# A change to a kernel

A Trainium2 kernel in raw Bass. Each change is traced through the code before it is run; then its result is given, and at the end why.

## The kernel

This version passes the check below. Parts that the changes do not touch are left out, as marked.

~~~python
from contextlib import ExitStack
import concourse.bass as bass
from concourse import mybir
ALU = mybir.AluOpType
ACT = mybir.ActivationFunctionType
AX = mybir.AxisListType
F32 = mybir.dt.float32
F16 = mybir.dt.float16
I32 = mybir.dt.int32
U32 = mybir.dt.uint32
P = 128
B, L, D = 4, 2048, 512
# ... lines 13 to 342 left out
                    pe.wait_ge(wmod_loaded[k], 16)
                for c in range(KC):
                    for k in range(2):
                        last = pe.matmul(mm[k][32 * k:32 * k + B, :], con["c_silu"][:, c, :], wmod[:, c, k * D:(k + 1) * D],
                                         start=c == 0, stop=c == KC - 1)
                last.then_inc(mod_ready, 1)
                pe.wait_ge(consts_ready, 1)
                turn(0, range(0, 2))
                pe.wait_ge(mod_done, 2)
                for s in range(2):
                    lanes = slice(32 * s, 32 * s + B)
                    for c in range(KC):
                        last = pe.transpose((pst, nps)[s][:, c * B:(c + 1) * B], mods[lanes, c * P:(c + 1) * P], con["ident"][lanes, lanes])
                last.then_inc(modT_ready, 1)
                turn(0, range(2, KC))
                pe.wait_ge(proj_lo, 1)
                for n in range(BLOCKS):
                    if n == 0:
                        query(0, 0)
                        turn(1, range(0, 2))
                        query(0, 1)
                        turn(1, range(2, KC))
                    else:
                        if n + 1 < BLOCKS:
                            turn(n + 1, range(0, 2))
                        query(n, 0)
                        if n + 1 < BLOCKS:
                            turn(n + 1, range(2, KC))
                        query(n, 1)
                    if n >= 2:
                        turn_norms(n - 2)
                    query(n, 2)
                    query(n, 3)
                for n in (BLOCKS - 2, BLOCKS - 1):
                    turn_norms(n)
def queries_of(t):
    return min(P, NQ - t * P)
def fetch_queries(pool, scratch, con, early, h):
    q_rows = scratch["q"].rearrange("b l (h r) -> (b l h) r", r=HD)
    u = h % 2
    need(pool, early["q_cut"], h - 1)
    for t in range(QT):
        n = queries_of(t)
        pool.indirect_dma_start(early["q_sel"][u][0:n, t, :], None, q_rows,
                                bass.IndirectOffsetOnAxis(ap=con["chosen"][0:n, t, h:h + 1], axis=0))\
            .then_inc(early["q_in"][u], 16)
def cut_queries(pool, early, h):
    u = h % 2
    sel, split = early["q_sel"][u], early["q_split"][u]
    pool.wait_ge(early["q_in"][u], (h // 2 + 1) * 16 * QT)
    need(pool, early["q_turned"], h - 1)
    pool.tensor_copy(split[:, :, 0:2 * HD].rearrange("p t (k r) -> p t k r", k=2),
                     sel[:, :, :].unsqueeze(2).to_broadcast([P, QT, 2, HD])).then_inc(early["q_high"], 1)
    pool.wait_ge(early["q_high"], h + 1)
    pool.tensor_tensor(split[:, :, 2 * HD:3 * HD], sel[:, :, :], split[:, :, 0:HD], ALU.subtract).then_inc(early["q_cut"], 1)
def bridge_views(early):
    k_max = [t[0:KROWS, 0:L // 2].bitcast(F16) for t in early["bridge"]]
    k_exp = [t[0:KROWS + 2, L // 2:L].bitcast(F16) for t in early["bridge"]]
    v_tok = [t[:, L:L + TILES * VCOLS].rearrange("p (t r) -> p t r", r=VCOLS) for t in early["bridge"]]
    return k_max, k_exp, v_tok
def keys_values(nc, keep, io, scratch, con, proj, h_hi, h_lo, early, ahead):
    BLOCKS = B * L // N
    PER_B = L // N
    ORDER = [BLOCKS - 2, BLOCKS - 1] + list(range(BLOCKS - 2))
    GROUPS = 2 * KC
    BITS = 31
    W = L // 2
    LOW = 32
    LOW_BITS = 5
    HIGH = -(-NQ // LOW)
    PARTS = 8
    QH = BH // PARTS
    SLOTS = HIGH * LOW
    CHOOSE = GROUPS + 4
    MODS = GROUPS
    RANK = 5 * GROUPS + 4
    MARK = 6 * GROUPS + 5
    SUM_AT = {MARK + 2 * p + 3 - p % 2: p for p in range(PARTS)}
    LIST = MARK + 25
    WARM = 11 * GROUPS + 4
# ... lines 423 to 429 stand in the diff
    LOAD_IN = {{3: 2, ONE_BANK: 11, ONE_BANK + 1: 14}.get(k, HALF_OF[k - 2] + 1): k for k in range(2, UNITS)}
    STEPS_AT = {}
    for k, half in HALF_OF.items():
        for step in range(8):
            STEPS_AT.setdefault(half * KC - KC + step if k in SLOW else half * KC + step // 2, []).append((k, step))
    with ExitStack() as stack:
        m = Memory(nc, stack)
        k32 = m.sb("k32", [P, KC, N], F32)
        k_hi = m.sb("k_hi", [P, KC, N], F16)
        k_lo = m.sb("k_lo", [P, KC, N], F16)
        v32 = m.sb("v32", [P, H, TB, VCOLS], F32)
        zeros = m.sb("zeros", [P, D], F32)
        spare = m.sb("t_spare", [P, 3 * W], F32)
        bv = early["bv"]
        bk = m.sb("bk", [P, KC], F32)
        mods = m.sb("mods2", [P, D], F32)
        sgn = m.sb("sgn", [P, D], F32)
        mag = m.sb("mag", [P, D], F32)
        raw = m.sb("raw", [P, D], F32)
        work = early["bridge"]
        f_src = [m.sb("f_src", [P, FF], F32), spare[:, 0:FF], m.sb("t_r", [P, W], F32)]
        f_amax, f_scale, f_inv = (m.sb(f"f_{k}", [P, FF // BLK], F32) for k in ("amax", "scale", "inv"))
        f_mg = m.sb("f_magic", [P, FF], F32)
        f_quant = m.sb("f_quant", [P, FF], F32)
        f_rows = [m.sb(f"f_row_{k}", [P, FF], F16) for k in ("hi", "lo")]
        f_hi, f_lo = ([m.sb(f"f_{k}", [P, FC, P], F16),
                       spare[:, FF + at:FF + at + FF // 2].bitcast(F16).rearrange("p (c n) -> p c n", n=P)]
                      for k, at in (("hi", 0), ("lo", FF // 2)))
        nrm, a, e = (spare[:, k * W:(k + 1) * W] for k in range(3))
        r = f_src[2]
        ones = m.sb("t_ones", [P, W], F32)
        pair = m.sb("t_pair", [P, P], F16)
        shift = m.sb("t_shift", [P, P], F32)
        best = m.sb("t_best", [P, 1], I32)
        trial = m.sb("t_trial", [P, 1], I32)
        count = m.sb("t_count", [P, 1], F16)
        enough = m.sb("t_enough", [P, 1], I32)
        left = m.sb("t_left", [P, 1], F32)
        slotT = m.sb("l_slotT", [P, TILES, BH], F32)
        high_i = m.sb("l_high_i", [P, TILES, BH], I32)
        low_i = m.sb("l_low_i", [P, TILES, BH], I32)
        high = m.sb("l_high", [P, PARTS, TILES, QH], F16)
        low = m.sb("l_low", [P, PARTS, TILES, QH], F16)
        row_i = m.sb("l_row_i", [P, TILES, QH], I32)
        row = m.sb("l_row", [P, TILES, QH], F16)
        base_i = m.sb("l_base_i", [P, BH], I32)
        base = m.sb("l_base", [P, BH], F32)
        row_at = [m.sb(f"l_row_at{u}", [P, TILES, HIGH, QH], F16) for u in range(2)]
        low_at = [w[:, :].bitcast(F16).rearrange("p (c q t h) -> p c q t h", c=LOW, q=2, t=TILES) for w in work]
        k_max, k_exp, v_tok = bridge_views(early)
        top4 = m.sb("top4", [P, QT - 1, 4], F32)
        exp_try = m.sb("exp_try", [P, 1], F32)
        blocks_of = m.sb("l_blocks", [HIGH * QH, PARTS, QH, LOW], F16)
        lists = m.sb("l_lists", [BH, SLOTS], F16)
        mm = [m.ps(f"mm{k}", [P, D]) for k in range(4)]
        c_ps = m.ps("c_ps", [P, N])
        g_ps = [m.ps(f"g_ps{k}", [P, N]) for k in range(2)]
        bias_loaded, ones_set, zeros_set = keep.sem("bias_loaded"), keep.sem("ones_set"), keep.sem("zeros_set")
        h_in = keep.sems("h_in", 2)
        k_ready, v_ready, k_done, v_done = keep.sem("k_ready"), keep.sem("v_ready"), keep.sem("k_done"), keep.sem("v_done")
        khi_done, klo_done, k_stored, v_stored = (keep.sem("khi_done"), keep.sem("klo_done"), keep.sem("k_stored"),
                                                  keep.sem("v_stored"))
        wmod_in, mod2_ready, mod2_step, mod2_done, mod_stored = (
            keep.sems("wmod_in", 2), keep.sem("mod2_ready"), keep.sem("mod2_step"), keep.sem("mod2_done"), keep.sem("mod_stored"))
        f_loaded, f_step, f_read, f_done = keep.sems("f_loaded", 2), keep.sem("f_step"), keep.sem("f_read"), keep.sem("f_done")
        f_turned, fhi_done, flo_done, f_stored = (keep.sem("f_turned"), keep.sem("fhi_done"), keep.sem("flo_done"),
                                                  keep.sems("f_stored", 2))
        nrm_loaded, pairs_set = keep.sem("nrm_loaded"), keep.sem("pairs_set")
        tried, counted, summed_up, settled = keep.sem("tried"), keep.sem("counted"), keep.sem("summed_up"), keep.sem("settled")
        pick_step, offset_ready, slot_done, slot_turned = (keep.sem("pick_step"), keep.sem("offset_ready"),
                                                           keep.sem("slot_done"), keep.sem("slot_turned"))
        rows_set, list_step, marked, high_set = keep.sem("l_rows_set"), keep.sem("l_step"), keep.sem("l_marked"), keep.sem("l_high_set")
        summed, taken, list_moved, list_in, list_turned = (keep.sem("l_summed"), keep.sem("l_taken"), keep.sem("l_moved"),
                                                           keep.sem("l_in"), keep.sem("l_turned"))
        warm_taken, warm_copied, warm_scored, warm_max = (keep.sem("warm_taken"), keep.sem("warm_copied"), keep.sem("warm_scored"),
                                                          keep.sem("warm_max"))
        warm_gathered, warm_top, warm_rows, ones_of_k = (keep.sem("warm_gathered"), keep.sem("warm_top"), keep.sem("warm_rows"),
                                                         keep.sem("ones_of_k"))
        (wk_hi, wk_lo), (wv_hi, wv_lo) = proj[1:3]
        o_blocks = scratch["o"].rearrange("b (j t p) d -> (b j) p t d", t=TB, p=P)
# ... lines 510 to 534 left out
        def unit_at(s, g):
            return UNIT_IN.get((s * GROUPS + g) // KC)
        def last_unit(s, g):
            return UNIT_IN.get((s * GROUPS + g) // KC - 1)
        def turned_unit(s, g):
            return UNIT_IN.get((s * GROUPS + g) // KC - 2)
        with nc.Block() as block:
            @block.sync
            def _(sp):
# ... lines 544 to 561 left out
                def store_unit(i):
                    u = buffer_of(i)
                    sp.wait_ge(f_turned, 32 * (i + 1))
                    for part, t in ((0, f_hi[u]), (1, f_lo[u])):
                        if is_down(i):
                            sp.dma_start(scratch["dn"][part].rearrange("p c (r n) -> r p c n", n=P)[i - GATE_UNITS],
                                         t[:, :, :]).then_inc(f_stored[u], 16)
                        else:
                            for w in range(2):
                                sp.dma_start(scratch["gu"][part, w].rearrange("p c (r n) -> r p c n", n=P)[i],
                                             t[:, w * KC:(w + 1) * KC, :]).then_inc(f_stored[u], 16)
                def next_unit(s, g):
                    i = LOAD_IN.get((s * GROUPS + g) // KC)
                    if i is not None:
                        load_unit(i)
                def done_unit(s, g):
                    if turned_unit(s, g) is not None:
                        store_unit(turned_unit(s, g))
                    if last_unit(s, g) is not None:
                        turn_unit(last_unit(s, g))
                def store_keys(s):
                    b, j = divmod(ORDER[s], PER_B)
                    sp.wait_ge(klo_done, s + 1)
                    for part, t in ((0, k_hi), (1, k_lo)):
                        sp.dma_start(scratch["k"][part, b].rearrange("(c p) l -> p c l", p=P)[:, :, j * N:(j + 1) * N],
                                     t[:, :, :]).then_inc(k_stored, 16)
                def store_values(s):
                    b, j = divmod(ORDER[s], PER_B)
                    sp.wait_ge(v_done, s * TB + 2 * TB)
                    sp.dma_start(scratch["v"][b].rearrange("h p t r -> p h t r")[:, :, j * TB:(j + 1) * TB, :],
                                 v32[:, :, :, :]).then_inc(v_stored, 16)
                def load_h(s):
                    sp.wait_ge(v_ready, (s - 1) * TB)
                    for part, t in ((0, h_hi[s % 2]), (1, h_lo[s % 2])):
                        sp.dma_start(t[:, :, :], scratch["h"][part, ORDER[s]]).then_inc(h_in[s % 2], 16)
                load_unit(0)
                sp.dma_start(bk[:, :], io["bk"]).then_inc(bias_loaded, 16)
                sp.dma_start(bv[:, :], io["bv"].unsqueeze(0).to_broadcast([P, D])).then_inc(bias_loaded, 16)
                for k in range(2):
                    sp.dma_start(nrm[k * BH:(k + 1) * BH, :], scratch["nrm"].rearrange("b h l -> (b h) l")[:, k * W:(k + 1) * W])\
                      .then_inc(nrm_loaded, 16)
                load_unit(1)
                for k in range(2):
                    at = 2 * (k + 1) * D
                    sp.dma_start(work[k][:, :].rearrange("p (k n) -> p k n", k=KC),
                                 io["wmod"].rearrange("(k p) n -> p k n", p=P)[:, :, at:at + 2 * D]).then_inc(wmod_in[k], 16)
                sp.wait_ge(zeros_set, 1)
                def load_key_rows(tiles, sems, h):
                    for k, part in enumerate((0, 1, 0)):
                        sp.dma_start(tiles[h][k * HD:(k + 1) * HD, :], scratch["k"][part, 0, h * HD:(h + 1) * HD, :]).then_inc(sems[h], 16)
                for s in range(BLOCKS):
                    next_unit(s, 0)
                    if 1 <= s < BLOCKS - 1:
                        load_h(s + 1)
                    if s == 11:
                        sp.wait_ge(k_stored, 32 * s)
                        load_key_rows(k_max, early["km_in"], 0)
                    if s == 13:
                        load_key_rows(k_exp, early["ke_in"], 0)
                    if s == 14:
                        load_key_rows(k_max, early["km_in"], 1)
                    if s == 14:
                        sp.wait_ge(v_stored, 16 * (s - 1))
                        sp.dma_start(v_tok[0][:, :, :], scratch["v"][0, 0]).then_inc(early["v_in"][0], 16)
                    if s >= 1:
                        store_values(s - 1)
                    next_unit(s, KC)
                    if 1 <= s < 1 + PER_B:
                        sp.dma_start(o_blocks[s - 1], zeros[:, :].unsqueeze(1).to_broadcast([P, TB, D]))\
                          .then_inc(con["o_zeroed"], 16)
                    if s * GROUPS < max(SUM_AT) <= (s + 1) * GROUPS:
                        sp.wait_ge(taken, PARTS)
                        for h in range(QH):
                            sp.dma_start(list_blocks[h], blocks_of[h:HIGH * QH:QH, :, h, :]).then_inc(list_moved, 16)
                        sp.wait_ge(list_moved, 16 * QH)
                        sp.dma_start(lists[:, :], scratch["list"]).then_inc(list_in, 16)
                    done_unit(s, 0)
                    store_keys(s)
                    if s == 3:
                        sp.wait_ge(mod2_done, 4)
                        for n in range(4):
                            sp.dma_start(scratch["mod"][:, 2 + n, :], mods[32 * n:32 * n + B, :]).then_inc(mod_stored, 16)
                    done_unit(s, KC)
                store_unit(UNITS - 1)
                store_values(BLOCKS - 1)
                sp.wait_ge(k_stored, 32 * BLOCKS)
                sp.wait_ge(v_stored, 16 * BLOCKS)
                sp.wait_ge(mod_stored, 16 * 4)
                for u in range(2):
                    sp.wait_ge(f_stored[u], 16 * stores_through(max(k for k in range(UNITS) if buffer_of(k) == u)))
            @block.gpsimd
            def _(pool):
                pool.iota(row_i[:, :, :], pattern=[[P, TILES], [0, QH]], base=0, channel_multiplier=1).then_inc(rows_set, 1)
                for b in range(B):
                    pool.iota(base_i[:, b * H:(b + 1) * H], pattern=[[1, H]], base=b * L * H, channel_multiplier=0)\
                        .then_inc(rows_set, 1)
                def scale_unit(i):
                    n = columns(i)
                    pool.wait_ge(f_read, i + 1)
                    pool.tensor_tensor(blocks(f_quant[:, 0:n]), blocks(f_quant[:, 0:n]), per_block(f_scale[:, 0:n // BLK], n // BLK),
                                       ALU.mult).then_inc(f_done, 1)
                for u in range(2):
                    pool.memset(early["q_sel"][u][:, :, :], 0.0).then_inc(early["q_zero"], 1)
                for s in range(BLOCKS):
                    if unit_at(s, 0) is not None:
                        scale_unit(unit_at(s, 0))
                    if s == 10:
                        pool.wait_ge(early["q_zero"], 2)
                        pool.wait_ge(early["listed"], 2)
                    if 10 <= s < 13:
                        fetch_queries(pool, scratch, con, early, s - 10)
                    pool.wait_ge(khi_done, s + 1)
                    pool.tensor_tensor(k_lo[:, :, :], k32[:, :, :], k_hi[:, :, :], ALU.subtract).then_inc(klo_done, 1)
                    if unit_at(s, KC) is not None:
                        scale_unit(unit_at(s, KC))
                    if 10 <= s < 13:
                        cut_queries(pool, early, s - 10)
            @block.vector
            def _(ve):
                def quantise(i, step):
                    n = columns(i)
                    nb = n // BLK
                    src, mg = source_of(i)[:, 0:n], f_mg[:, 0:n]
                    amax, scale, inv = f_amax[:, 0:nb], f_scale[:, 0:nb], f_inv[:, 0:nb]
                    if step == 0:
                        ve.wait_ge(f_loaded[i % 2], 16 * loads_through(i))
                    else:
                        ve.wait_ge(f_step, i * F_STEPS + step)
                    if step == 0:
                        ve.tensor_reduce(amax, blocks(src), AX.X, ALU.max, apply_absolute_value=True).then_inc(f_step, 1)
                    elif step == 1:
                        need(ve, f_done, i)
                        ve.tensor_scalar(scale, amax, 1.0 / 6.0, 1e-12, ALU.mult, ALU.max).then_inc(f_step, 1)
                    elif step == 2:
                        ve.reciprocal(inv, scale).then_inc(f_step, 1)
                    elif step == 3:
                        ve.scalar_tensor_tensor(out=blocks(src), in0=blocks(src), scalar=TIE_DOWN,
                                                in1=per_block(inv, nb), op0=ALU.mult, op1=ALU.mult).then_inc(f_step, 1)
                    elif step == 4:
                        ve.tensor_scalar(mg.bitcast(I32), src.bitcast(I32), EXP_BITS, None, ALU.bitwise_and).then_inc(f_step, 1)
                    elif step == 5:
                        ve.tensor_scalar(mg, mg, 1.0, ROUND, ALU.max, ALU.mult).then_inc(f_step, 1)
                    elif step == 6:
                        ve.tensor_tensor(src, src, mg, ALU.add).then_inc(f_step, 1)
                    else:
                        need(ve, flo_done, i)
                        ve.tensor_tensor(f_quant[:, 0:n], src, mg, ALU.subtract).then_inc(f_read, 1)
                def low_of_unit(i):
                    n = columns(i)
                    ve.wait_ge(fhi_done, i + 1)
                    ve.scalar_tensor_tensor(out=f_rows[1][:, 0:n], in0=f_quant[:, 0:n], scalar=F_UP, in1=f_rows[0][:, 0:n],
                                            op0=ALU.mult, op1=ALU.subtract).then_inc(flo_done, 1)
                def take_mod(n):
                    if n == 0:
                        ve.wait_ge(mod2_ready, 1)
                    lanes = slice(32 * n, 32 * n + B)
                    src, out = g_ps[0][lanes, :], mods[lanes, :]
                    if n == 1:
                        ve.tensor_copy(out, src).then_inc(mod2_done, 1)
                    elif n == 2:
                        ve.tensor_scalar(out, src, 1.0, None, ALU.add).then_inc(mod2_done, 1)
                    else:
                        at = 4 * (n // 3)
                        ve.tensor_scalar(sgn[lanes, :], src, 0.0, 0.5, ALU.is_ge, ALU.subtract).then_inc(mod2_step, 1)
                        ve.tensor_copy(raw[lanes, :], src).then_inc(mod2_step, 1)
                        ve.wait_ge(mod2_step, at + 2)
                        ve.scalar_tensor_tensor(out=mag[lanes, :], in0=raw[lanes, :], scalar=-1.0, in1=raw[lanes, :],
# ... lines 729 to 1062 left out
def attend(nc, keep, scratch, con, ffn, early, ahead, shared, banks, then):
# ... lines 1064 to 1078 left out
    with ExitStack() as stack:
# ... lines 1080 to 1126 left out
        with nc.Block() as block:
            @block.sync
            def _(sp):
                f_front, f_run = then["sync"](sp, o_divided, o_stored)
                def load_k_max(h, u):
                    need(sp, max_ready, h * CH - CH)
                    for k, part in enumerate((0, 1, 0)):
                        sp.dma_start(k_max[u][k * HD:(k + 1) * HD, :], k_d[part][h]).then_inc(km_in[u], 16)
                def load_k_exp(h, u):
                    need(sp, s_ready, h * STEPS - STEPS)
                    for k, part in enumerate((0, 1, 0)):
# ... lines 1138 to 1456 left out
def feed_forward(nc, keep, io, scratch, con, proj, ffn, early, shared, banks):
# ... lines 1458 to 1824 left out
    def tensor(pe, divided):
# ... lines 1826 to 1867 left out
        def down(t):
            need(pe, z_done, t)
            for k, (c0, n) in enumerate(T2_CHUNKS):
# ... lines 1871 to 2003 left out
~~~

## The check

Each version is built for the chip and then run in the instruction-level simulator with its race detector on. The run must end, and the outputs must be finite and agree with the reference within bounds. A version can fail by a data race, a semaphore race, a deadlock, NaN or inf, wrong values, a read of memory that it has not written, or a refusal by the build. The simulator fills memory that was never written with NaN and refuses most reads of bytes that still belong to an earlier tile.

## Change 1, to the kernel above

~~~diff
--- before.py
+++ after.py
@@ -423,7 +423,7 @@
     GATE_UNITS = FF // P
     UNITS = GATE_UNITS + B
     F_STEPS = 7
-    UNIT_IN = {h: k for k, h in enumerate((0, 1, 4, 6, 8, 10, 18, 19, 21, 22, 24, 25, 27, 28, 30))}
+    UNIT_IN = {h: k for k, h in enumerate((0, 1, 4, 6, 8, 10, 17, 18, 20, 21, 23, 24, 26, 27, 29))}
     HALF_OF = {k: h for h, k in UNIT_IN.items()}
     ONE_BANK = 6
     SLOW = range(2, ONE_BANK)
@@ -642,7 +642,6 @@
                         for n in range(4):
                             sp.dma_start(scratch["mod"][:, 2 + n, :], mods[32 * n:32 * n + B, :]).then_inc(mod_stored, 16)
                     done_unit(s, KC)
-                store_unit(UNITS - 1)
                 store_values(BLOCKS - 1)
                 sp.wait_ge(k_stored, 32 * BLOCKS)
                 sp.wait_ge(v_stored, 16 * BLOCKS)
~~~

### Trace

1. Hunk 1 alters `UNIT_IN`: units 0 to 5 keep halves 0, 1, 4, 6, 8, 10, and units 6 to 14 each move one half earlier, to 17, 18, 20, 21, 23, 24, 26, 27, 29. `HALF_OF`, `LOAD_IN`, `STEPS_AT`, `unit_at`, `last_unit` and `turned_unit` follow. Touched: `f_src`, `f_mg`, `f_quant`, `f_hi`/`f_lo`, and semaphores `f_loaded`, `f_step`, `f_read`, `f_done`, `f_turned`, `f_stored`. Hunk 2 removes `store_unit(UNITS - 1)` after the sync loop, with its wait on `f_turned` and its `f_stored` increments.

2. Sizes: KC = 512/128 = 4, GROUPS = 8, and a half is KC groups. The list has 15 entries, so units are 0 to 14. N is not printed; the old code's last unit at half 30, turned at 31 and stored after the loop, fits BLOCKS = 16, that is, halves 0 to 31.

3. Is unit 14 still stored? Old: half 30, turned at 31, `turned_unit` would need half 32, hence the extra call. New: half 29. At s=15, g=0 (half 30) `last_unit` gives `UNIT_IN.get(29)` = 14, so `turn_unit(14)` is issued. At s=15, g=KC (half 31) `turned_unit` gives `UNIT_IN.get(29)` = 14, so `store_unit(14)` runs and waits `f_turned >= 480`. It is stored exactly once.

4. Do the removed waits leave a hole? The closing `sp.wait_ge(f_stored[u], 16 * stores_through(...))` remains for both buffers, and the number of stores is unchanged. The block still ends only after the last store has landed.

5. Loads: unit 2 at half 1, 3 at 2, 4 at 5, 5 at 7, 6 at 11, 7 at 14 are all as before. Units 8 to 14 load at 18, 19, 21, 22, 24, 25, 27 (each one earlier). The keys are distinct, so no unit is lost. Unit 6's steps start at group 68, long after its load at half 11; unit 7's at group 72, after half 14. Each step 0 still has `ve.wait_ge(f_loaded[i % 2], 16 * loads_through(i))`. The body of `load_unit` is left out.

6. Steps: unit 6 fills groups 68 to 71, two per group. `SUM_AT` is 56, 57, 60, 61, 64, 65, 68, 69, so the last two sums now share half 17 with unit 6. Could sync's `sp.wait_ge(taken, PARTS)` at s=8 deadlock? Sync stops there before `done_unit(8, 0)`. Halves 14, 15 and 16 hold no unit, so nothing turned or stored waits behind it, and unit 6's load was issued at half 11. Unit 6's step 7 needs `flo_done` 6, from unit 5 at half 10. No cycle on the printed lines.

7. Does overlapping the sums share memory? The marks use `row_at`, `low_at` (in `bridge`), `high` and `low`; the unit uses `f_src`, `f_mg` and `f_quant`. `spare` is shared with `nrm`, `a` and `e`, but the load that first takes it over (7) has not moved. Turned halves in `spare` are written at 18 or later, later still than that load.

8. GpSimd: unit 6 is scaled at s=8, KC; 7 at s=9; 8 and 9 at s=10; 10 at s=11, KC; 11 at s=12; 12 and 13 at s=13; 14 at s=14, KC. At s=10 `scale_unit(8)` comes before `pool.wait_ge(early["listed"], 2)`; it needs `f_read` 9 from group 83, and its `f_done` precedes the wait, so unit 9's step 1 at group 84 (`need(ve, f_done, i)`) is not held by the listing. At s=11 unit 10's scaling stands before `cut_queries(1)`, with its producer steps in groups 92 to 95, where WARM = 92 begins. Could the warm work there need that cut? Head 1's keys load only at s=14, and head 0's cut is issued at s=10. That suggests no cycle, though the warm lines are left out.

9. Buffer reuse: successive units remain at least one half apart, adjacent pairs followed by a gap as before. `f_quant` reuse stays behind `need(ve, flo_done, i)`, `f_scale` behind `f_done`. Unit order is unchanged, so each count threshold keeps its meaning.

10. No fault is found. The riskiest new access is the store of unit 14 at half 31, closed by `sp.wait_ge(f_turned, 32 * (i + 1))` after the turn at half 30 and by the final `f_stored` waits. The residual risk is a stall in unprinted warm or listing code. The forecast is a pass.

Verdict before the run: it passes the check (chance of passing: 84 in 100).

### Result

The version passed the check. It also gave the right result on a Trainium2 chip.

## Why change 1 passed

A near version failed with a data race:

~~~text
RaceCondition: Single-core race (core 0)
WRITE(dn_d) without proper synchronization with prior op WRITE(dn_d) that updates f_stored0 to 624, but this WRITE only waited on f_stored0 >= 608. Both are SDMA packets (numbered per (queue, engine) ring, over the whole run, in the order their producers registered them): prior is packets on HWDGE queue of SP (qSPDynamicHW) engines 0,1,2,3,4,5,6,7,8,9,10,11,12,13,14,15 (#298 on engine 0); current is packets on HWDGE queue of SP (qSPDynamicHW) engines 0,1,2,3,4,5,6,7,8,9,10,11,12,13,14,15 (#300 on engine 0): same ring (engine 0), but no packet from #298 up to (not including) #300 carries DMB or [cut]
[cut]
~~~

From that version to this one:

~~~diff
--- before.py
+++ after.py
@@ -643,5 +643,4 @@
                             sp.dma_start(scratch["mod"][:, 2 + n, :], mods[32 * n:32 * n + B, :]).then_inc(mod_stored, 16)
                     done_unit(s, KC)
-                store_unit(UNITS - 1)
                 store_values(BLOCKS - 1)
                 sp.wait_ge(k_stored, 32 * BLOCKS)
~~~

The easiest place to break was the last unit's store. With `UNIT_IN` ending at 29, `done_unit(15, KC)` is half 31 and `turned_unit` looks up half 29, which is unit 14, so the loop itself calls `store_unit(14)`. The turn is issued at half 30, and `sp.wait_ge(f_turned, 32 * (i + 1))` holds the store until it is done. Only with the old end at half 30 did that store need a call after the loop.

The near version kept `store_unit(UNITS - 1)` as well, so unit 14 was written twice to `scratch["dn"][part]`. The repeat meets the same `f_turned` threshold, already satisfied, and nothing makes it wait on `f_stored0` for the first store. The message fits: the prior write to `dn_d` takes `f_stored0` to 624, while the current one had waited only for 608. Likely #298 is part 0 of the first store and #300 part 0 of the repeat; the message does not name the code lines.

The Trainium skill's DMA page gives the deciding rule: two DMAs on one queue or engine are not ordered in their writes, and a wait on the first's completion semaphore orders them. With the extra call removed, each unit is stored once, and the final `f_stored[u]` waits still cover it.

The trace in hindsight. The forecast was right. Step 3 decided it: half 29 gives `last_unit` at half 30 and `turned_unit` at half 31, so unit 14 "is stored exactly once"; that is the property the near version breaks. Step 4 correctly kept the closing `f_stored[u]` waits. Recounted, the `SUM_AT` keys 56 to 69, the load halves 18 to 27 and the GpSimd positions in step 8 agree with the code.

Steps 5, 7 and 8 leaned on left-out lines: the body of `load_unit`, which unit takes over `spare`, and the warm work from group 92. The trace also inferred 16 blocks from the old schedule. The pass settles, for this run, the doubt about a stall in the warm or listing code, and the version gave the right result on the chip.

To carry over. When a pipelined schedule moves so that its last item drains inside the loop, check that the drain call after the loop goes too; a second DMA write to the same DRAM rows must be ordered after the first's completion, for example by a wait on its completion semaphore, since sharing a queue does not order them.
